# A change to a kernel

A Trainium2 kernel in raw Bass. Each change is traced through the code before it is run; then its result is given, and at the end why.

## The inputs

From the reference program:

~~~python
kernel_name = 'mk_macaron_d2_jaxref_r8_3e36d1'
~~~

The reference program's inputs, by name, type and shape:

~~~text
L0_attn_x: float32 [8, 256, 128]
L0_attn_Wqkv: float32 [384, 128]
L0_attn_Wout: float32 [128, 128]
L0_attn_bout: float32 [128]
L0_ffn_gate_w: float32 [128, 8]
L0_ffn_w1: float32 [8, 128, 512]
L0_ffn_w2: float32 [8, 512, 128]
L1_attn_W_q: float32 [128, 128]
L1_attn_b_q: float32 [128]
L1_attn_W_k: float32 [128, 128]
L1_attn_b_k: float32 [128]
L1_attn_W_v: float32 [128, 128]
L1_attn_b_v: float32 [128]
L1_attn_W_o: float32 [128, 128]
L1_attn_b_o: float32 [128]
L1_attn_rel_k_table: float32 [5, 8]
L1_attn_rel_v_table: float32 [5, 8]
L1_ffn_gate_W: float32 [8, 128]
L1_ffn_w1_e: float32 [8, 128, 512]
L1_ffn_w3_e: float32 [8, 128, 512]
L1_ffn_w2_e: float32 [8, 512, 128]
L1_ffn_w1_s: float32 [8, 128, 64]
L1_ffn_w3_s: float32 [8, 128, 64]
L1_ffn_w2_s: float32 [8, 64, 128]
~~~

## The kernel

This version passes the check below. Parts that the changes do not touch are left out, as marked.

~~~python
from contextlib import ExitStack
import numpy as np
import concourse.bass as bass
from concourse import mybir
FP32 = mybir.dt.float32
BF16 = mybir.dt.bfloat16
FP32R = mybir.dt.float32r
I32 = mybir.dt.int32
U32 = mybir.dt.uint32
ALU = mybir.AluOpType
ACT = mybir.ActivationFunctionType
AX = mybir.AxisListType
P = 128
B, S, D = 8, 256, 128
TPB = S // P
T = B * TPB
# ... lines 17 to 21 left out
GROUP = 4
# ... lines 23 to 25 left out
FETCHED = 12
SLOTS = 16
# ... lines 28 to 66 left out
        self.left = self.sb("probs_left", [P, T, E])
# ... lines 68 to 77 left out
        views, at = {}, 0
# ... lines 79 to 98 left out
        self.sem, self.base = net.shared(name)
        net.counts[name] = self.base + 16 * many
    def at(self, n):
        return self.base + 16 * n
class Chain:
    def __init__(self, eng, sem, base=0):
        self.eng, self.sem, self.base, self.n = eng, sem, base, 0
# ... lines 106 to 109 left out
    def then_wait(self, ins):
        self.eng.wait_ge(self.sem, self(ins))
class Tally:
    def __init__(self, net, name, per, turns=B):
        self.sem, self.base = net.shared(name)
        self.new = self.base == 0
        self.per = per
        net.counts[name] = self.base + turns * per
    def prime(self, eng):
        if self.new:
            eng.sem_inc(self.sem, 1)
    def at(self, n, k):
        return n * self.per + (self.base + k + 1)
class Spread:
    def __init__(self, net, name):
        self.net = net
# ... lines 126 to 131 left out
    def vector(self, dve, g):
        net, v = self.net, self.net.nc.vector
        tiles = range(g * GROUP, (g + 1) * GROUP)
# ... lines 135 to 144 left out
        at = slice(g * GROUP, (g + 1) * GROUP)
        v.tensor_scalar_add(net.vareps[:, at], net.mv[:, at, 1], EPS).then_inc(self.var_ready, 1)
    def gpsimd(self, pool, groups=range(T // GROUP)):
        net = self.net
        for g in groups:
            pool.wait_ge(self.var_ready, self.var_at + g + 1)
            at = slice(g * GROUP, (g + 1) * GROUP)
            net.nc.gpsimd.tensor_tensor(net.rstd[:, at], net.vareps[:, at], net.minus_half[:, at],
                                        ALU.pow).then_inc(self.rstd_ready, 1)
    def wait(self, dve, g):
        dve.wait_ge(self.rstd_ready, self.rstd_at + g + 1)
class Front:
    def __init__(self, net, name, gate_w, normed, early):
        self.net, self.gate_w, self.normed, self.early = net, gate_w, normed, early
        groups = T // GROUP - early
        self.spread = Spread(net, name)
# ... lines 161 to 184 left out
    def early_rows(self, pool, g):
        self.spread.gpsimd(pool, range(g, g + 1))
        self.spread.wait(pool, g)
# ... lines 188 to 191 left out
        net = self.net
# ... lines 193 to 199 left out
        net, nc = self.net, self.net.nc
# ... lines 201 to 204 left out
        net, at = self.net, self.columns(g)
# ... lines 206 to 214 left out
        net = self.net
        return net.nc.tensor.matmul(net.bank[7][:, t * E:(t + 1) * E], net.xnT[:, t * P:(t + 1) * P], self.gate_w,
                                    start=True, stop=True)
    def vector(self, dve, chain, unit):
        net, v = self.net, self.net.nc.vector
# ... lines 220 to 228 left out
        for g in range(first, groups):
            if g + 1 < groups:
                self.spread.vector(dve, g + 1)
            self.spread.wait(dve, g)
# ... lines 233 to 251 left out
        net, nc = self.net, self.net.nc
# ... lines 253 to 258 left out
        net = self.net
# ... lines 260 to 262 left out
        net = self.net
# ... lines 264 to 283 left out
    at = slice(t, t + 1)
    return ops.tensor_scalar(dst, net.x[:, at, :].rearrange("p a d -> p (a d)"), net.mv[:, at, 0],
                                       net.rstd[:, at], ALU.subtract, ALU.mult)
class ExpertChoice:
    def __init__(self, net, name, gate_w, w1, w2, loaded, weights=None, attention=None):
        self.net, self.gate_w, self.w1, self.w2, self.weights = net, gate_w, w1, w2, weights
        self.before = net.ready
# ... lines 291 to 303 left out
        self.turned = Tally(net, "choice_turned", 1, HALVES)
# ... lines 305 to 313 left out
        self.spread = Tally(net, "choice_spread", E // 2, pairs)
# ... lines 315 to 321 left out
        net.ready = (self.added.sem, self.added.at(pairs, 0))
# ... lines 323 to 338 left out
    def largest_logits(self, dve, h):
        net, v, at = self.net, self.net.nc.vector, self.tiles_of(h)
# ... lines 341 to 344 left out
        v.tensor_tensor(net.logit[:, at, :], lg, net.rmax[:, at].unsqueeze(2).to_broadcast([P, HALF, E]),
                        ALU.subtract).then_inc(self.logit.sem, 1)
    def probabilities(self, dve, h):
        net, v, at, chain = self.net, self.net.nc.vector, self.tiles_of(h), self.chains[h]
# ... lines 349 to 351 left out
        chain.then_wait(v.tensor_tensor(net.prob[:, at, :], net.prob[:, at, :],
                                        net.rsum[:, at].unsqueeze(2).to_broadcast([P, HALF, E]), ALU.mult))
# ... lines 354 to 356 left out
        net, v = self.net, self.net.nc.vector
# ... lines 358 to 360 left out
        net, v, chain = self.net, self.net.nc.vector, self.chains[h]
# ... lines 362 to 365 left out
    def positions(self, dve, h):
        net, v, chain = self.net, self.net.nc.vector, self.chains[h]
        chain(v.scalar_tensor_tensor(net.gateT[:, :], net.leftT[:, :], 0.0, net.probT[:, :], ALU.is_lt, ALU.mult))
# ... lines 369 to 371 left out
        chain.then_wait(v.tensor_tensor(net.posT[:, :], net.probT[:, :], net.leftT[:, :], ALU.mult))
        v.tensor_copy(net.posTb[h], net.posT[:, :]).then_inc(self.picked.sem, 1)
        assert chain.n == self.router_steps.per, chain.n
    def gates_and_positions(self, dve, h):
        net, v, at = self.net, self.net.nc.vector, self.tiles_of(h)
        dve.wait_ge(self.turned.sem, self.turned.at(h, 1))
# ... lines 378 to 382 left out
    def prime_vector(self, dve):
        for t in (self.xn, self.logit, self.router_steps, self.picked, self.routed, self.prepared,
                  self.spread, self.summed, self.added):
            t.prime(dve)
    def vector(self, dve):
        net, v = self.net, self.net.nc.vector
# ... lines 389 to 403 left out
        def prepare_tile(i, q):
# ... lines 405 to 408 left out
            v.tensor_tensor(net.pick[:, q, :, :], pos.unsqueeze(2).to_broadcast([P, E, CAP]),
                            net.numbers[:, :].unsqueeze(1).to_broadcast([P, E, CAP]), ALU.is_equal
# ... lines 411 to 415 left out
        def spread(i, e):
# ... lines 417 to 419 left out
            v.tensor_scalar(net.back[:, both, :], net.bank[6].rearrange("p (a k) -> p a k", a=2),
                            net.number_col[:, :], None, ALU.is_equal).then_inc(self.spread.sem, 1)
        def add(i, e):
# ... lines 423 to 425 left out
            for q in range(4):
                t = i * 4 + q
                at = slice(t, t + 1) if isinstance(t, int) else bass.ds(t, 1)
                z = net.bank[4 + q // 2][:, (q % 2) * D:(q % 2 + 1) * D]
                if e == 0:
                    ins = v.tensor_scalar(net.acc[:, q, :], z, net.gate[:, at, e], None, ALU.mult)
                else:
                    ins = v.scalar_tensor_tensor(net.acc[:, q, :], z, net.gate[:, at, e], net.acc[:, q, :],
                                                 ALU.mult, ALU.add)
# ... lines 435 to 455 left out
        def experts(i, more):
            for e in range(E + 2):
                if e < E and e % 2 == 0:
                    spread(i, e)
# ... lines 460 to 479 left out
            at = slice(i * 4, i * 4 + 4) if isinstance(i, int) else bass.ds(i * 4, 4)
            v.scalar_tensor_tensor(net.x[:, at, :], net.accb[:, :, :], 0.5, net.x[:, at, :], ALU.mult,
# ... lines 482 to 484 left out
        net, g = self.net, self.net.nc.gpsimd
# ... lines 486 to 497 left out
    def gpsimd(self, pool):
        self.split_rows(pool, 0)
        self.group_front(pool, 1, 0)
        self.group_front(pool, 1, 1)
        self.split_rows(pool, 1)
# ... lines 503 to 521 left out
        at = self.tiles_of(h)
# ... lines 523 to 525 left out
    def prime_scalar(self, act):
        for t in (self.xnT, self.exps, self.xgT, self.hidden, self.ycopied):
            t.prime(act)
    def scalar(self, act):
        net, nc = self.net, self.net.nc
# ... lines 531 to 572 left out
        net = self.net
# ... lines 574 to 581 left out
        net = self.net
# ... lines 583 to 589 left out
        net = self.net
        pe.wait_ge(self.router_steps.sem, self.router_steps.at(h, 5))
        pr = net.gate[:, self.tiles_of(h), :].rearrange("p t e -> p (t e)")
        for tt in range(TPB):
# ... lines 594 to 596 left out
    def turn_choice(self, pe, h):
        net = self.net
# ... lines 599 to 603 left out
        ins.then_inc(self.turned.sem, 1)
    def prime_tensor(self, pe):
        for t in (self.xnT_psum, self.logits, self.probT_psum, self.turned, self.gathered, self.bcast,
                  self.up, self.down, self.combined):
            t.prime(pe)
    def tensor(self, pe):
        net, nc, mm = self.net, self.net.nc, self.net.nc.tensor.matmul
# ... lines 611 to 620 left out
        def gather(i):
            pe.wait_ge(self.spread.sem, self.spread.at(i, 0))
# ... lines 623 to 633 left out
        def broadcast(i, e):
# ... lines 635 to 639 left out
            pe.wait_ge(self.spread.sem, self.spread.at(i, e // 2))
# ... lines 641 to 657 left out
        def combine(i, e):
            pe.wait_ge(self.ycopied.sem, self.ycopied.at(i, e + 1))
            pe.wait_ge(self.spread.sem, self.spread.at(i, e // 2 + 1))
# ... lines 661 to 692 left out
def choice_buffers(net):
# ... lines 694 to 697 left out
    net.shared_upper = net.late_rounded[:, net.choice_at + CHOICE_WORDS - 2 * F:]
    net.rowsels = v["row_selectors"].rearrange("r (i m) -> r i m", i=2)
    net.posTb = [v["pick_number_T_bf16"][:, h * S:(h + 1) * S] for h in range(HALVES)]
    net.posT = v["pick_number_T"]
    front = net.kv2[:, :, :, :, :].rearrange("p a b c d -> p (a b c d)"), net.xnT
    net.half_normed = [f[:, 0:HALF * D].rearrange("p (t d) -> p t d", t=HALF) for f in front]
    net.half_xnT = [f[:, HALF * D:2 * HALF * D] for f in front]
    net.probT, net.leftT, net.gateT = v["prob_T"], v["left_T"], v["gate_T"]
    net.pos = v["pick_number"].rearrange("p (t e) -> p t e", e=E)
    net.y = v["pick_results"].rearrange("p (a d) -> p a d", a=2)
    net.xnq = net.prod2[:, :, :, :].rearrange("p a b d -> p (a b) d")
    net.pick = net.xnT_upper.rearrange("p (q e k) -> p q e k", q=4, e=E)
    parts = net.xnT_lower[:, 0:2 * 4 * D].rearrange("p (i q d) -> p i q d", i=2, q=4)
    net.xnq_upper, net.xnq_lower = parts[:, 0], parts[:, 1]
    third = net.choice_at // 3
    net.back = net.late[:, third:2 * third].rearrange("p (a k) -> p a k", a=4)
    net.xgT = net.late[:, 2 * third:3 * third].rearrange("p (e b k) -> p e b k", e=E, b=2)
    net.numbers = net.sb("numbers_row", [P, CAP])
    net.number_col = net.sb("numbers_column", [P, 1])
    net.choice_steps = net.sem("choice_constants_steps")
    net.choice_const = net.sem("choice_constants_ready")
# ... lines 719 to 731 left out
        ins = g.affine_select(out=part, in_=part, compare_op=ALU.is_equal, fill=0.0, base=-2 * E * i,
                              pattern=[[-1, E], [-E, 2], [0, CAP]], channel_multiplier=1)
# ... lines 734 to 738 left out
    at = T * D
    net.normed_rows = v["normed"].rearrange("p (t d) -> p t d", t=T)
    net.back_rows = net.late[:, 0:T * TOP * D].rearrange("p (t k d) -> p t k d", t=T, k=TOP)
    after = T * D + 2 * 2 * P
    net.block_rows = net.late[:, after:after + FETCHED * D].rearrange("p (s d) -> p s d", s=FETCHED)
    net.block_T = net.late_rounded[:, at:at + 4 * P].rearrange("p (i s k) -> p i s k", i=2, s=2)
    net.at_row = v["at_row"].rearrange("p (s k) -> p s k", s=RING)
    net.in_block = v["in_block"].rearrange("p (c i b) -> p c i b", c=T * TOP, i=2)
    net.which_block = net.xnT[:, 0:T * TOP * BLOCKS].rearrange("p (c b) -> p c b", c=T * TOP)
    net.results = net.xnT[:, 0:SLOTS * D].rearrange("p (s d) -> p s d", s=SLOTS)
    net.hidden = net.hid[:, 0].rearrange("p (s f) k -> p s (f k)", s=2)
    net.hiddenT = net.hid[:, 1].rearrange("p (s f) k -> p s f k", s=2)
    net.place = net.sb("row_places", [P, T, TOP], U32)
    small = net.v[:, :, :, :].rearrange("p a b d -> p (a b d)")
    net.choice_gate = small[:, 0:32].rearrange("p (t k) -> p t k", k=TOP)
    net.choice_block = small[:, 32:64].rearrange("p (t k) -> p t k", k=TOP)
    net.choice_row = small[:, 64:96].rearrange("p (t k) -> p t k", k=TOP)
    net.choice_parts = small[:, 96:160].bitcast(U32).rearrange("p (i t k) -> p i t k", i=2, k=TOP)
    net.sorted = small[:, 160:160 + 2 * BLOCKS].rearrange("p (i b) -> p i b", i=2)
    net.source = small[:, 240:240 + BLOCKS].bitcast(U32)
    net.empty = small[:, 280:280 + BLOCKS]
    net.target = small[:, 320:320 + BLOCKS].bitcast(U32)
    net.chosen = net.sb("chosen_bf16", [P, T, E], BF16)
    net.blocks = net.sb("blocks_by_expert", [P, E])
    net.block_end = net.sb("block_ends", [P, E])
    net.expert_of = net.sb("expert_of_block", [1, BLOCKS], I32)
# ... lines 765 to 802 left out
class TokenChoice:
    def __init__(self, net, name, gate_w, w2, weights, expert=None):
# ... lines 805 to 829 left out
        self.turned = Tally(net, "tokens_turned", n, 1)
# ... lines 831 to 844 left out
    def sync(self, sp):
# ... lines 846 to 851 left out
        for slot, landed in enumerate(self.returned):
            sp.wait_ge(landed.sem, landed.at(len(range(slot, BLOCKS, SLOTS))))
# ... lines 854 to 858 left out
    def prime_vector(self, dve):
        for t in (self.front.xn, self.front.lower, self.front.logit, self.router_steps, self.selected, self.placed,
                  self.experts, self.gated, self.out, self.rows_lower, self.at_row, self.indexed, self.added):
            t.prime(dve)
    def vector(self, dve):
# ... lines 864 to 869 left out
        def gated(i):
            dve.wait_ge(self.act.sem, self.act.at(0, i + 1))
            dve.wait_ge(self.up.sem, self.up.at(0, 2 * i + 2))
            dve.wait_ge(self.turned.sem, self.turned.at(0, max(i - 1, 0)))
            v.tensor_tensor(net.hidden[:, i % 2, :], net.sil[:, i % 2, :], net.bank[2 + i % 2],
                            ALU.mult).then_inc(self.gated.sem, 1)
# ... lines 876 to 879 left out
        def out(i):
# ... lines 881 to 883 left out
            if kind == "shared":
                v.scalar_tensor_tensor(net.x[:, n, :], y, SHARED, net.x[:, n, :], ALU.mult,
                                       ALU.add).then_inc(self.out.sem, 1)
                return
            slot, turn = n % SLOTS, n // SLOTS
            if turn:
                dve.wait_ge(self.returned[slot].sem, self.returned[slot].at(turn))
            v.tensor_scalar(net.results[:, slot, :], y, net.sorted[:, 1, n:n + 1], None,
                            ALU.mult).then_inc(self.out.sem, 1)
# ... lines 893 to 900 left out
        def at_rows(r):
# ... lines 902 to 904 left out
            v.tensor_tensor(net.at_row[:, :, :], net.row_numbers[:, :].unsqueeze(1).to_broadcast([P, RING, P]),
                            row.unsqueeze(2).to_broadcast([P, RING, P]), ALU.is_equal).then_inc(self.at_row.sem, 1)
# ... lines 907 to 927 left out
        for g in range(groups):
# ... lines 929 to 934 left out
            if attention and g == 1:
                dve.wait_ge(*self.group_done(0))
                attention.spread.vector(dve, 0)
            if attention and g == 2:
                attention.spread.wait(dve, 0)
# ... lines 940 to 947 left out
    def token_choice(self, dve, chain, unit):
# ... lines 949 to 957 left out
        for t in range(T):
            ins = v.match_replace(net.left[:, t, :], net.top8[:, t, :], net.prob[:, t, :], TAKEN)
        chain.then_wait(ins)
        v.tensor_scalar(net.chosen[:, :, :], net.left[:, :, :], 0.0, None, ALU.is_lt).then_inc(self.selected.sem, 1)
        unit(0)
        taken = net.logit
        chain(v.tensor_scalar(taken[:, :, :], net.left[:, :, :], 0.0, None, ALU.is_lt))
        chain.then_wait(v.tensor_scalar(net.left[:, :, :], net.left[:, :, :], 0.0, 0.25, ALU.is_lt, ALU.mult))
        chain(v.tensor_tensor(net.gate[:, :, :], net.left[:, :, :], net.prob[:, :, :], ALU.mult))
# ... lines 967 to 970 left out
        chain.then_wait(v.tensor_tensor_scan(temp[1], net.resume[:, :, :].rearrange("p e t -> p (e t)"), temp[0], 0.0,
                                             ALU.mult, ALU.add))
        chain(v.tensor_tensor(by_expert[2], by_expert[1][:, :, T - 1:T].to_broadcast([P, E, T]),
                              net.block_sizes[:, :].unsqueeze(1).to_broadcast([P, E, T]), ALU.is_gt))
# ... lines 975 to 979 left out
        chain.then_wait(v.scalar_tensor_tensor(by_expert[0], net.blocks[:, :].unsqueeze(2).to_broadcast([P, E, T]),
                                               float(P), by_expert[0], ALU.mult, ALU.add))
# ... lines 982 to 984 left out
        chain.then_wait(v.tensor_tensor(by_tile[1], by_tile[1], taken[:, :, :], ALU.mult))
# ... lines 986 to 995 left out
        chain.then_wait(v.tensor_tensor(by_tile[2], by_tile[1], later[:, :].unsqueeze(2).to_broadcast([P, T, E]),
                                        ALU.is_equal))
        chain.then_wait(v.tensor_tensor(by_tile[2], by_tile[2], net.gate[:, :, :], ALU.mult))
# ... lines 999 to 1002 left out
    def in_blocks(self, dve, chain, r):
        net, v = self.net, self.net.nc.vector
        at, every = slice(r * RING, (r + 1) * RING), [P, RING, BLOCKS]
        flat = lambda c: c[:, :, :].rearrange("p t k -> p (t k)")[:, at].unsqueeze(2).to_broadcast(every)
        chain.then_wait(v.tensor_tensor(net.which_block[:, at, :], net.block_numbers[:, :].unsqueeze(1).to_broadcast(every),
                                        flat(net.choice_block), ALU.is_equal))
        v.tensor_tensor(net.in_block[:, at, 0, :], net.which_block[:, at, :], flat(net.choice_number), ALU.mult)
        v.tensor_tensor(net.in_block[:, at, 1, :], net.which_block[:, at, :], flat(net.choice_gate),
                        ALU.mult).then_inc(self.placed.sem, 1)
    def block_experts(self, dve, chain):
        net, v = self.net, self.net.nc.vector
        after = net.accb[0:1, :, :].rearrange("p a d -> p (a d)")[:, 0:BLOCKS * E].rearrange("p (n e) -> p n e", e=E)
        chain.then_wait(v.tensor_tensor(after, net.block_numbers[0:1, :].unsqueeze(2).to_broadcast([1, BLOCKS, E]),
                                        net.block_end[0:1, :].unsqueeze(1).to_broadcast([1, BLOCKS, E]), ALU.is_ge))
        number = net.acc[0:1, 0, 0:BLOCKS]
        chain.then_wait(v.reduce_sum(number, after, AX.X))
        v.tensor_scalar(net.expert_of[:, :], number, float(E - 1), float(F), ALU.min,
                        ALU.mult).then_inc(self.experts.sem, 1)
    def block_sources(self, dve, chain):
# ... lines 1022 to 1026 left out
        chain(v.tensor_scalar(net.empty[:, :], choice, 0.0, float(NOWHERE), ALU.is_equal, ALU.mult))
# ... lines 1028 to 1031 left out
    def gpsimd(self, pool):
        net, g = self.net, self.net.nc.gpsimd
        self.front.spread.gpsimd(pool, range(self.front.early, T // GROUP))
        def fetch(b):
            slot = b % FETCHED
            if b >= FETCHED:
                pool.wait_ge(self.rowsT.sem, self.rowsT.at(0, b - FETCHED + 1))
            source = bass.IndirectOffsetOnAxis(ap=net.source[:, b:b + 1], axis=0)
            g.indirect_dma_start(net.block_rows[:, slot, :], None, self.token_rows, source
                                 ).then_inc(self.fetched[slot].sem, 16)
        for landed in self.stored:
            pool.wait_ge(landed.sem, landed.at(1))
        pool.wait_ge(self.indexed.sem, self.indexed.at(0, 1))
        for b in range(FETCHED):
            fetch(b)
        for b in range(BLOCKS):
            slot = b % SLOTS
            pool.wait_ge(self.out.sem, self.out.at(0, self.first_block + b + 1))
            target = bass.IndirectOffsetOnAxis(ap=net.target[:, b:b + 1], axis=0)
            g.indirect_dma_start(self.result_rows, target, net.results[:, slot, :], None,
                                 bounds_check=T * P * TOP - 1, oob_is_err=False).then_inc(self.returned[slot].sem, 16)
            if b + FETCHED < BLOCKS:
                fetch(b + FETCHED)
    def prime_scalar(self, act):
        for t in (self.front.xnT, self.front.exps, self.act, self.hidT, self.rows_upper):
            t.prime(act)
    def scalar(self, act):
# ... lines 1059 to 1066 left out
        def hidden_T(i):
            act.wait_ge(self.turned.sem, self.turned.at(0, i + 1))
# ... lines 1069 to 1089 left out
    def prime_tensor(self, pe):
        for t in (self.front.xnT_psum, self.front.logits, self.counted, self.up, self.turned, self.down, self.rowsT,
                  self.moved):
            t.prime(pe)
    def tensor(self, pe):
# ... lines 1095 to 1136 left out
        def turn_rows(b):
            slot = b % FETCHED
            pe.wait_ge(self.fetched[slot].sem, self.fetched[slot].at(b // FETCHED + 1))
            pe.wait_ge(self.rows_lower.sem, self.rows_lower.at(0, b))
            nc.tensor.transpose(net.bank[7][:, 0:P], net.block_rows[:, slot, :],
                                net.ident[:, :]).then_inc(self.rowsT.sem, 1)
        def turn_hidden(i):
# ... lines 1144 to 1148 left out
            ins.then_inc(self.turned.sem, 1)
# ... lines 1150 to 1196 left out
class Attention:
    def __init__(self, net, name, rel, w, tokens=None):
        self.net, self.name, self.rel, self.w = net, name, rel, w
# ... lines 1200 to 1204 left out
        self.pairs = ((0, 0), (1, 0), (1, 1)) if rel else ((0, 0), (1, 1))
        self.units = [(qt, kt, u) for qt, kt in self.pairs for u in range(2)]
        nu = len(self.units)
        self.units_first = sum(1 for qt, _, _ in self.units if qt == 0)
        self.spread = Spread(net, name)
# ... lines 1210 to 1213 left out
        self.proj_read = Tally(net, "attn_proj_read", 2)
# ... lines 1215 to 1218 left out
        self.qkT = Tally(net, "attn_qkT", 4)
        self.a_scored = Tally(net, "attn_a_scored", nu)
        self.amax = Tally(net, "attn_amax", nu)
        self.mparts = Tally(net, "attn_mparts", 1)
        self.qTb = Tally(net, "attn_qTb", 2)
# ... lines 1224 to 1226 left out
        self.special = Tally(net, "attn_special", 1)
        self.pspecial = Tally(net, "attn_pspecial", 1)
        self.attended = Tally(net, "attn_attended", 2)
        self.oT_psum = Tally(net, "attn_oT_psum", 1)
        self.oT = Tally(net, "attn_oT", 1)
# ... lines 1232 to 1241 stand in the diff
    def permute(self, copy, dst, src, back=False):
        if self.rel:
            return copy(dst[:, 0:S], src[:, 0:S])
        for tt in range(TPB):
            runs = ((slice(tt * P, tt * P + 120), slice(tt * 120, tt * 120 + 120)),
# ... lines 1247 to 1254 left out
    def turns(self, eng, first, step):
        first()
        for n in range(B):
            step(n, n % 2, n + 1 < B, n + 2 < B)
# ... lines 1259 to 1267 left out
    def prime_vector(self, dve):
        for t in (self.xn, self.proj_read, self.parts, self.stacks, self.amax, self.mparts, self.special, self.attended,
                  self.added, self.vready, self.front_steps, self.max_steps, self.back_steps):
            t.prime(dve)
    def vector(self, dve):
# ... lines 1273 to 1275 left out
        if not self.begun:
            self.spread.vector(dve, 0)
            self.spread.wait(dve, 0)
        def project(n, b, tt, chain):
            dve.wait_ge(self.proj.sem, self.proj.at(n, tt + 1))
            main, shifted = self.projected(n, tt)
            if self.rel:
                chain(v.tensor_tensor(net.qk[:, tt, :], main[:, 0:2 * D], net.add_far[:, 0:2 * D], ALU.add))
                chain(v.tensor_tensor(net.v[:, b, tt, :], main[:, 2 * D:3 * D], net.add_far[:, 2 * D:3 * D], ALU.add))
                chain(v.tensor_tensor(net.kv2[:, b, tt, 0, :], main[:, D:3 * D], net.add_self[:, :], ALU.add))
                v.tensor_tensor(net.kv2[:, b, tt, 1, :], shifted[:, 0:2 * D], net.add_prev[:, :],
                                ALU.add).then_inc(self.proj_read.sem, 1)
            else:
                chain(v.tensor_copy(net.qk[:, tt, :], main[:, 0:2 * D]))
                v.tensor_copy(net.v[:, b, tt, :], main[:, 2 * D:3 * D]).then_inc(self.proj_read.sem, 1)
        def split(n, b, chain, between=lambda: None, then=lambda: None):
            dve.wait_ge(self.proj_read.sem, self.proj_read.at(n, 2))
            chain.then_wait(v.tensor_copy(net.part[:, 0], net.qk[:, :, :]))
            chain.then_wait(v.tensor_tensor(net.rest[:, :, :], net.qk[:, :, :], net.part[:, 0], ALU.subtract))
# ... lines 1295 to 1300 left out
            for tt in range(TPB):
                slots = net.qs[:, b, tt, :, 0:48].rearrange("p h (s d) -> p h s d", d=HD)
                for i, (first, many) in enumerate(SPLIT_Q):
                    q = net.part[:, i, tt, 0:D].rearrange("p (h d) -> p h d", d=HD).unsqueeze(2)
                    v.tensor_copy(slots[:, :, first:first + many, :], q.to_broadcast([P, H, many, HD]))
                slots = net.ks[:, tt, :, 0:48].rearrange("p h (s d) -> p h s d", d=HD)
                for i, first, many, step in SPLIT_K:
                    k = net.part[:, i, tt, D:2 * D].rearrange("p (h d) -> p h d", d=HD).unsqueeze(2)
                    ins = v.tensor_copy(slots[:, :, first:first + (many - 1) * step + 1:step, :],
                                        k.to_broadcast([P, H, many, HD]))
                ins.then_inc(self.stacks.sem, 1)
        def special_scores(n, b, chain):
# ... lines 1313 to 1322 stand in the diff
            chain.then_wait(v.tensor_scalar(sp[:, 0, 1, :], sp[:, 0, 1, :], net.first_row[:, :], None, ALU.add))
        def special_values(n, b, chain):
            sp = net.sp[:, b]
            dve.wait_ge(self.pspecial.sem, self.pspecial.at(n, 1))
            if self.rel:
                for tt in range(TPB):
                    v2 = net.kv2[:, b, tt, :, D:2 * D].rearrange("p b (h d) -> p b h d", d=HD)
                    ins = v.tensor_tensor(net.prod2[:, tt, :, :].rearrange("p b (h d) -> p b h d", d=HD), v2,
                                          sp[:, tt, :, :].unsqueeze(3).to_broadcast([P, 2, H, HD]), ALU.mult)
# ... lines 1332 to 1335 left out
            else:
                chain.then_wait(v.tensor_scalar(net.spsum[:, :, :], sp[:, :, 0, :], 12.0, None, ALU.mult))
        def largest(n, a):
            qt, kt, u = self.units[a]
            dve.wait_ge(self.a_scored.sem, self.a_scored.at(n, a + 1))
            out = net.mx[:, int(kt != qt), qt, :].rearrange("p (j r) -> p r j", r=2)[:, :, 4 * u:4 * u + 4]
            v.reduce_max(out, net.scores[:, 0].rearrange("p r (j k) -> p r j k", j=4), AX.X).then_inc(self.amax.sem, 1)
        def maximum(n, b, chain):
# ... lines 1344 to 1346 left out
            if self.rel:
# ... lines 1348 to 1352 left out
            v.tensor_scalar(net.mneg[:, :, :], m, -1.0, None, ALU.mult)
            mrow = [net.qs[:, b, :, :, 48 + i] for i in range(3)]
            chain.then_wait(v.tensor_scalar(mrow[0], m, -1.0, None, ALU.mult))
# ... lines 1356 to 1358 left out
            if self.rel:
                ins = v.tensor_tensor(sp, sp, net.mneg[:, :, :].unsqueeze(2).to_broadcast([P, TPB, 2, H]), ALU.add)
# ... lines 1361 to 1363 left out
        def finish(n, qt, chain):
            dve.wait_ge(self.pv_tokens.sem, self.pv_tokens.at(n, qt + 1))
            pv = net.bank[6 + qt].rearrange("p (h s) -> p h s", s=VS)
            den = net.den[:, qt, :]
            chain.then_wait(v.tensor_tensor(den, pv[:, :, HD], net.spsum[:, qt, :], ALU.add))
            chain.then_wait(v.reciprocal(den, den))
            o = net.att[:, qt, :].rearrange("p (h d) -> p h d", d=HD)
            src = pv[:, :, 0:HD]
            if self.rel:
                chain.then_wait(v.tensor_tensor(o, src, net.prod2[:, qt, 0, :].rearrange("p (h d) -> p h d", d=HD),
                                                ALU.add))
                src = o
            v.tensor_tensor(o, src, den.unsqueeze(2).to_broadcast([P, H, HD]),
                            ALU.mult).then_inc(self.attended.sem, 1)
        def add(n):
            dve.wait_ge(self.y.sem, self.y.at(n, 1))
            dve.wait_ge(self.biased.sem, self.biased.at(n, 1))
            at = slice(n * TPB, (n + 1) * TPB) if isinstance(n, int) else bass.ds(n * TPB, TPB)
# ... lines 1382 to 1384 left out
        def values(n, b):
            if isinstance(n, int) and n == 0:
# ... lines 1387 to 1395 left out
        def first():
            if not self.begun:
                self.normalise(dve, 0)
            front = chain_of(self.front_steps, 0)
            dve.wait_ge(net.att_const, 1)
            for g in range(1, 3):
                self.spread.vector(dve, g)
# ... lines 1403 to 1407 left out
            assert front.n == self.front_steps.per, front.n
            self.spread.vector(dve, T // GROUP - 1)
            project_and_maximise(0, 0)
            values(0, 0)
            self.spread.wait(dve, T // GROUP - 1)
        def project_and_maximise(n, b, with_max=True, with_front=True, then=lambda: None, late=lambda: None):
            most = len(self.units)
            if with_front:
                front = chain_of(self.front_steps, n + 1)
            maxima = iter(range(most))
            def some(many):
                for _ in range(many if with_max else 0):
# ... lines 1420 to 1422 left out
            if with_front:
                project(n + 1, 1 - b, 0, front)
            some(1)
            if with_front:
# ... lines 1427 to 1430 left out
                assert front.n == self.front_steps.per, front.n
            for a in maxima if with_max else ():
                largest(n, a)
            then()
            if with_max:
# ... lines 1436 to 1438 left out
        def step(n, b, with_max, with_front):
            back = chain_of(self.back_steps, n)
            if with_front:
                self.normalise(dve, n + 2)
            special_values(n, b, back)
            if self.follow and n in (B - 4, B - 3):
                k = n - (B - 4)
                dve.wait_ge(self.added.sem, self.added.at(2 * k + 1, 1))
                self.follow.statistics(dve, 0, k)
            if self.follow and n == B - 1:
# ... lines 1449 to 1452 left out
            late = (lambda: None) if isinstance(n, int) and n == 0 else (lambda: add(n - 1))
            def then():
                if self.follow and n == B - 1:
                    self.follow.best_eight(dve, 0, range(3, 6))
                finish(n, 0, back)
                if self.follow and n == B - 1:
                    self.follow.best_eight(dve, 0, range(6, 7))
                finish(n, 1, back)
            project_and_maximise(n + 1, 1 - b, with_max, with_front, then, late)
            if with_max:
                values(n + 1, 1 - b)
            assert back.n == self.back_steps.per, back.n
            if self.follow and n == B - 1:
                self.follow.best_eight(dve, 0, range(7, 8))
                self.follow.positions(dve, 0)
            if not with_max:
                add(n)
        self.turns(dve, first, step)
# ... lines 1471 to 1477 stand in the diff
                self.follow.group_front(pool, 0, 0)
            xt = net.x[:, n * TPB:(n + 1) * TPB, :]
# ... lines 1480 to 1485 stand in the diff
    def prime_scalar(self, act):
        for t in (self.xnT, self.qkT, self.qTb, self.exps, self.pspecial, self.pvT, self.oT):
            t.prime(act)
    def scalar(self, act):
        net, nc = self.net, self.net.nc
        def normed(n):
            act.wait_ge(self.xnT_psum.sem, self.xnT_psum.at(n, 1))
            self.permute(nc.scalar.copy, net.xnTb[:, 1:1 + S], net.bank[4][:, 0:S]).then_inc(self.xnT.sem, 1)
        def stacked(n, b, groups):
            for g in groups:
# ... lines 1496 to 1503 stand in the diff
        def special(n, b):
            act.wait_ge(self.special.sem, self.special.at(n, 1))
            sp = net.sp[:, b] if self.rel else net.sp[:, b, :, 0, :]
            nc.scalar.activation(sp, sp, ACT.Exp).then_inc(self.pspecial.sem, 1)
        def exponentials(n):
            for i in range(len(self.units)):
# ... lines 1510 to 1512 left out
                if i == self.units_first:
                    by_head(n, 0)
                if self.follow and n == B - 2 and i < 2:
                    self.follow.copy_group(act, 0, i)
            by_head(n, 1)
        def by_head(n, qt):
            act.wait_ge(self.pv.sem, self.pv.at(n, (self.units_first, len(self.units))[qt]))
            nc.scalar.copy(net.pvT[:, qt, :], net.bank[6 + qt]).then_inc(self.pvT.sem, 1)
        def turned(n):
            act.wait_ge(self.oT_psum.sem, self.oT_psum.at(n, 1))
            self.permute(nc.scalar.copy, net.oT[:, :], net.bank[5][:, S:2 * S], back=True).then_inc(self.oT.sem, 1)
        def first():
            for n in range(2):
# ... lines 1526 to 1539 stand in the diff
            if not with_max:
                turned(n)
        self.turns(act, first, step)
    def prime_tensor(self, pe):
        for t in (self.xnT_psum, self.proj, self.stackT, self.stackTm, self.a_scored, self.b_scored, self.pv,
                  self.pv_tokens, self.oT_psum, self.y):
            t.prime(pe)
    def tensor(self, pe):
        net, nc, mm = self.net, self.net.nc, self.net.nc.tensor.matmul
        w = self.w
# ... lines 1550 to 1562 stand in the diff
                    ins = mm(net.scores[:, slot, r, jj * P:(jj + 1) * P], left[rows, 4 * u + jj, :],
                             right[rows, 4 * u + jj, :], start=not mask, stop=(not mask or jj == 3),
                             skip_group_check=True)
            return ins
        def turn_normed(n):
            pe.wait_ge(self.xn.sem, self.xn.at(n, 1))
            pe.wait_ge(self.qkT.sem, self.qkT.at(n, 0))
# ... lines 1570 to 1572 left out
        def project(n, tt):
            pe.wait_ge(self.xnT.sem, self.xnT.at(n, 1))
            main, shifted = self.projected(n, tt)
            pe.wait_ge(self.proj_read.sem, self.proj_read.at(n, tt if n else 0))
            ins = mm(main[:, 0:3 * D], net.xnTb[:, 1 + tt * P:1 + (tt + 1) * P], w["qkv"],
                     start=True, stop=True)
            if self.rel:
                if tt == 0 and not (isinstance(n, int) and n < 3):
# ... lines 1581 to 1589 left out
        def stacks(n, b, groups):
            for g in groups:
                if g % 2 == 0:
                    pe.wait_ge(self.stacks.sem, self.stacks.at(n, g // 2 + 1))
                if g == 0:
                    pe.wait_ge(self.proj_read.sem, self.proj_read.at(n, 2))
                if g == 1 and not (isinstance(n, int) and n < 3):
                    pe.wait_ge(self.added.sem, self.added.at(n - 3, 1))
                if g >= 2:
                    pe.wait_ge(self.qkT.sem, self.qkT.at(n, g - 1))
                src = (net.qs[:, b, 0], net.ks[:, 0], net.qs[:, b, 1], net.ks[:, 1])[g]
# ... lines 1601 to 1614 stand in the diff
            pe.wait_ge(self.mparts.sem, self.mparts.at(n, 1))
            pe.wait_ge(self.attended.sem, self.attended.at(n, 0))
            for tt in range(TPB):
                turn_stack(net.qs[:, b, tt], net.bankb[6 + tt]).then_inc(self.stackTm.sem, 1)
        def values(n, b, i):
            qt, kt, u = self.units[i]
# ... lines 1621 to 1623 left out
            first = i == 0 or self.units[i - 1][0] != qt
            for jj in range(4):
                for r in range(2):
                    h = 2 * (4 * u + jj) + r
                    rows, cols = slice(32 * (h % 4), 32 * (h % 4) + VS), slice(h // 4 * P, (h // 4 + 1) * P)
                    ins = mm(net.bank[6 + qt][rows, cols], net.vaug[:, kt, h, :],
                             net.pT[:, i % 2, r, jj * P:(jj + 1) * P], start=(first and jj < 2),
                             stop=(kt == qt and u == 1 and jj >= 2), skip_group_check=True)
            ins.then_inc(self.pv.sem, 1)
        def by_token(n, qt):
            pe.wait_ge(self.pvT.sem, self.pvT.at(n, qt + 1))
            for c in range(H // 4):
                ins = nc.tensor.transpose(net.bank[6 + qt][:, c * P:(c + 1) * P], net.pvT[:, qt, c * P:(c + 1) * P],
                                          net.ident[:, :])
            ins.then_inc(self.pv_tokens.sem, 1)
        def turn_attended(n):
            pe.wait_ge(self.attended.sem, self.attended.at(n, 2))
            if not (isinstance(n, int) and n + 2 >= B):
                pe.wait_ge(self.qkT.sem, self.qkT.at(n + 2, 4))
            for tt in range(TPB):
                ins = nc.tensor.transpose(net.bank[5][:, S + tt * P:S + (tt + 1) * P], net.att[:, tt, :],
                                          net.ident[:, :])
            ins.then_inc(self.oT_psum.sem, 1)
        def output(n):
            pe.wait_ge(self.oT.sem, self.oT.at(n, 1))
            for tt in range(TPB):
                y = net.bank[5][:, S + tt * D:S + (tt + 1) * D]
                ins = mm(y, net.oT[:, tt * P:(tt + 1) * P], w["out"], start=True, stop=True)
            ins.then_inc(self.y.sem, 1)
        def first():
            turn_normed(0)
            project(0, 0)
            project(0, 1)
            stacks(0, 0, range(4))
            turn_normed(1)
            for a in range(nu):
                query_scores(0, 0, a)
# ... lines 1661 to 1679 stand in the diff
                query_scores(n + 1, 1 - b, 1)
            if with_front:
                project(n + 2, 1)
            for i in range(nu):
                if i + 1 < nu:
                    key_scores(n, b, i + 1)
                values(n, b, i)
                if with_max and i + 2 < nu:
                    query_scores(n + 1, 1 - b, i + 2)
                if self.follow and n == B - 2 and i == 0:
                    pe.wait_ge(self.added.sem, self.added.at(n - 1, 1))
                    self.follow.turn_group(pe, 0, 1)
                if i == self.units_first:
                    by_token(n, 0)
            if with_front:
                stacks(n + 2, b, (0, 1))
            by_token(n, 1)
            if with_front:
# ... lines 1698 to 1706 stand in the diff
                self.follow.turn_choice(pe, 0)
        self.turns(pe, first, step)
def attention_buffers(net):
    sb = net.sb
    net.xnTb = sb("normed_T_batch", [P, 1 + S])
    block, lower = net.sb_twice("attention_front", [P, 9 * S])
    v = net.carve(block, dict(q_k=(P, TPB * 2 * D, FP32), bf16_parts=(P, 3 * TPB * 2 * D, BF16),
                              split_rest=(P, TPB * 2 * D, FP32), special_products=(P, TPB * 2 * D, FP32)))
    net.qk = v["q_k"].rearrange("p (t c) -> p t c", t=TPB)
    net.part = v["bf16_parts"].rearrange("p (i t c) -> p i t c", i=3, t=TPB)
    net.rest = v["split_rest"].rearrange("p (t c) -> p t c", t=TPB)
    net.prod = v["special_products"].rearrange("p (t a d) -> p t a d", t=TPB, a=2)
# ... lines 1719 to 1724 left out
    net.kv2, upper = net.sb_twice("kv_self_and_previous", [P, 2, TPB, 2, 2 * D])
# ... lines 1726 to 1732 left out
    net.qT = net.hid[:, 0].rearrange("p a b -> p (a b)").bitcast(BF16).rearrange("p (t u k) -> p t u k", t=TPB, k=P)
# ... lines 1734 to 1736 left out
    net.kT = net.late[:, stacks:3 * stacks].bitcast(BF16).rearrange("p (b t u k) -> p b t u k", b=2, t=TPB, k=P)
# ... lines 1738 to 1755 left out
def attention_constants(net, block_gpsimd):
# ... lines 1757 to 1780 left out
    chain.then_wait(g.tensor_scalar(far[:, 0:D], net.bias[:, 0:D], SCALE, None, ALU.mult))
    for kv in range(2):
        b = net.bias[:, (1 + kv) * D:(2 + kv) * D].rearrange("p (h d) -> p h d", d=HD)
        for row, dst in ((0, far[:, (1 + kv) * D:(2 + kv) * D]), (1, net.add_prev[:, kv * D:(kv + 1) * D]),
                         (2, net.add_self[:, kv * D:(kv + 1) * D])):
            ins = g.tensor_tensor(dst.rearrange("p (h d) -> p h d", d=HD), b,
                                  net.table[:, kv, row, :].unsqueeze(1).to_broadcast([P, H, HD]), ALU.add)
    for q in (net.wqkv0[:, 0:D], net.wqkv1[:, 0:D]):
        ins = g.tensor_scalar(q, q, SCALE, None, ALU.mult)
    chain.then_wait(ins)
def attention_mask(net, dve):
# ... lines 1792 to 1795 left out
    for tt in range(TPB):
        v.tensor_copy(net.ks[:, tt, :, MASKED], patches.unsqueeze(1).to_broadcast([P, H, 7]))
        for b in range(2):
            ins = v.tensor_scalar(net.qs[:, b, tt, :, MASKED], patches.unsqueeze(1).to_broadcast([P, H, 7]), -1.0,
                                  -NEG, ALU.add, ALU.mult)
# ... lines 1801 to 1804 left out
def build(nc, x, l0_qkv, l0_out, l0_bout, l1_q, l1_k, l1_v, l1_bq, l1_bk, l1_bv, l1_out, l1_bout, rel_k, rel_v,
          l0_gate, l0_w1, l0_w2, l1_gate, l1_w1, l1_w3, l1_w2, l1_s1, l1_s3, l1_s2, out, stages=range(6)):
    with ExitStack() as ctx:
# ... lines 1808 to 1830 left out
        patched = dict(qkv=net.wqkv0[:, :], out=l0_wout[:, :], bias=l0_bias[:, :], loaded=(att_loaded, 4 * 16),
                       mask=(None, None), maskT=(None, None))
        causal = dict(qkv=net.wqkv1[:, :], out=l1_wout[:, :], bias=l1_bias[:, :], loaded=(att_loaded, 4 * 16),
                      mask=((slice(P - 1, P), net.causal[:, 0, P - 1:P]), (slice(0, P), net.causal[:, 1, :])),
# ... lines 1835 to 1850 left out
        first_attention = next((stage for stage in made if isinstance(stage, Attention)), None)
        block = ctx.enter_context(nc.Block())
        @block.sync
        def _(sp):
# ... lines 1855 to 1866 left out
            for i, b in enumerate((l1_bq, l1_bk, l1_bv)):
                sp.dma_start(net.bias[:, i * D:(i + 1) * D], row(b).to_broadcast([P, D])).then_inc(net.biases, 16)
            for i, t in enumerate((rel_k, rel_v)):
                sp.dma_start(net.table[:, i, :, :].rearrange("p r d -> p (r d)"),
                             row(t.rearrange("r d -> (r d)")[0:3 * HD]).to_broadcast([P, 3 * HD])
# ... lines 1872 to 1874 left out
            sp.dma_start(l0_bias[:, :], row(l0_bout).to_broadcast([P, D])).then_inc(att_loaded, 16)
            sp.dma_start(l1_bias[:, :], row(l1_bout).to_broadcast([P, D])).then_inc(att_loaded, 16)
# ... lines 1877 to 1882 left out
            tokens = [stage for stage in made if isinstance(stage, TokenChoice)]
# ... lines 1884 to 1892 left out
        def _(pool):
# ... lines 1894 to 1900 left out
            made[0].split_steps.prime(pool)
# ... lines 1902 to 1907 left out
            for stage in made[1:]:
                stage.gpsimd(pool)
                if isinstance(stage, ExpertChoice):
# ... lines 1911 to 1939 left out
def kernel(**inputs):
# ... lines 1941 to 1949 left out
    out = nc.dram_tensor("out_x", (B, S, D), FP32, kind="ExternalOutput").ap()
# ... lines 1951 to 1953 left out
~~~

## The check

Each version is built for the chip and then run in the instruction-level simulator with its race detector on. The run must end, and the outputs must be finite and agree with the reference within bounds. A version can fail by a data race, a semaphore race, a deadlock, NaN or inf, wrong values, a read of memory that it has not written, or a refusal by the build. The simulator fills memory that was never written with NaN and refuses most reads of bytes that still belong to an earlier tile.

## Change 1, to the kernel above

~~~diff
--- before.py
+++ after.py
@@ -1232,10 +1232,12 @@
         self.y = Tally(net, "attn_y", 1)
         self.added = Tally(net, "attn_added", 1)
         self.biased = Tally(net, "attn_biased", 1)
-        self.front_steps = Tally(net, "attn_front_steps", 12 if rel else 5)
+        self.front_steps = Tally(net, "attn_front_steps", 11 if rel else 5)
         self.max_steps = Tally(net, "attn_max_steps", 6 if rel else 4)
         self.back_steps = Tally(net, "attn_back_steps", 9 if rel else 5)
         self.vready = Tally(net, "attn_vready", 1)
+        if rel:
+            self.products = Tally(net, "attn_products", 1)
         self.pvT = Tally(net, "attn_pvT", 2)
         self.pv_tokens = Tally(net, "attn_pv_tokens", 2)
         net.ready = (self.added.sem, self.added.at(B, 0))
@@ -1313,10 +1315,7 @@
             if not self.rel:
                 return
             sp = net.sp[:, b]
-            for tt in range(TPB):
-                ins = v.tensor_tensor(net.prod[:, tt, :, :], net.kv2[:, b, tt, :, 0:D],
-                                      net.qk[:, tt, 0:D].unsqueeze(1).to_broadcast([P, 2, D]), ALU.mult)
-            chain.then_wait(ins)
+            dve.wait_ge(self.products.sem, self.products.at(n, 1))
             chain.then_wait(v.reduce_sum(
                 sp.rearrange("p a b h -> p (a b h)"),
                 net.prod[:, :, :, :].rearrange("p a b (h d) -> p (a b h) d", d=HD), AX.X))
@@ -1471,7 +1470,20 @@
     def gpsimd(self, pool):
         net, g = self.net, self.net.nc.gpsimd
         self.biased.prime(pool)
-        self.spread.gpsimd(pool)
+        def products(n, b):
+            pool.wait_ge(self.proj_read.sem, self.proj_read.at(n, 2))
+            for tt in range(TPB):
+                ins = g.tensor_tensor(net.prod[:, tt, :, :], net.kv2[:, b, tt, :, 0:D],
+                                      net.qk[:, tt, 0:D].unsqueeze(1).to_broadcast([P, 2, D]), ALU.mult)
+            ins.then_inc(self.products.sem, 1)
+        if self.rel:
+            self.products.prime(pool)
+            self.spread.gpsimd(pool, range(3))
+            products(0, 0)
+            self.spread.gpsimd(pool, range(3, T // GROUP))
+            products(1, 1)
+        else:
+            self.spread.gpsimd(pool)
         pool.wait_ge(*self.w["loaded"])
         for n in range(B):
             if self.follow and n == B - 1:
@@ -1480,6 +1492,8 @@
             pool.wait_ge(self.xn.sem, self.xn.at(n, 1))
             g.tensor_tensor(xt, xt, self.w["bias"].unsqueeze(1).to_broadcast([P, TPB, D]),
                             ALU.add).then_inc(self.biased.sem, 1)
+            if self.rel and n + 2 < B:
+                products(n + 2, n % 2)
         if self.follow:
             self.follow.group_front(pool, 0, 1)
             pool.wait_ge(self.stacks.sem, self.stacks.at(B - 1, 2))
@@ -1496,8 +1510,8 @@
                 dst = (net.qT[:, 0], net.kT[:, b, 0], net.qT[:, 1], net.kT[:, b, 1])[g]
                 act.wait_ge(self.stackT.sem, self.stackT.at(n, g + 1))
                 nc.scalar.copy(dst.rearrange("p j t -> p (j t)"), net.bankb[4 + g % 2]).then_inc(self.qkT.sem, 1)
-        def shifted_queries(n):
-            for tt in range(TPB):
+        def shifted_queries(n, tiles):
+            for tt in tiles:
                 act.wait_ge(self.stackTm.sem, self.stackTm.at(n, tt + 1))
                 nc.scalar.copy(net.qTm[:, tt].rearrange("p j t -> p (j t)"), net.bankb[6 + tt]
                                ).then_inc(self.qTb.sem, 1)
@@ -1526,14 +1540,15 @@
                 normed(n)
                 stacked(n, n, range(4))
         def step(n, b, with_max, with_front):
+            if not (isinstance(n, int) and n == 0):
+                turned(n - 1)
             special(n, b)
             if self.follow and n == B - 1:
                 self.follow.exponentials(act, 0)
-            shifted_queries(n)
-            if not (isinstance(n, int) and n == 0):
-                turned(n - 1)
+            shifted_queries(n, (0,))
             if with_front:
                 normed(n + 2)
+            shifted_queries(n, (1,))
             exponentials(n)
             if with_front:
                 stacked(n + 2, b, range(4))
@@ -1550,13 +1565,14 @@
         nu = len(self.units)
         pe.wait_ge(net.att_const, 1)
         pe.wait_ge(*w["loaded"])
-        def score(slot, left, right, u, mask):
+        def score(slot, left, right, u, mask, operands=lambda: None):
             for r in range(2 if mask else 0):
                 bank = net.scores[:, slot, r, :]
                 cols, m = mask
                 out = bank.rearrange("p (j k) -> p j k", j=4)[:, :, cols]
                 mm(out, net.identb[:, :], m.unsqueeze(1).to_broadcast([P, 4, m.shape[1]]), start=True, stop=False,
                    skip_group_check=True)
+            operands()
             for jj in range(4):
                 for r in range(2):
                     rows = slice(64 * r, 64 * r + 64)
@@ -1601,14 +1617,15 @@
                 turn_stack(src, net.bankb[4 + g % 2]).then_inc(self.stackT.sem, 1)
         def query_scores(n, b, a):
             qt, kt, u = self.units[a]
-            if a == 0:
-                pe.wait_ge(self.qkT.sem, self.qkT.at(n, 4))
+            def turned():
+                if a == 0:
+                    pe.wait_ge(self.qkT.sem, self.qkT.at(n, 4))
             pe.wait_ge(self.amax.sem, self.amax.at(n, a))
-            score(0, net.qT[:, qt], net.kT[:, b, kt], u, w["mask"][kt == qt]).then_inc(self.a_scored.sem, 1)
+            score(0, net.qT[:, qt], net.kT[:, b, kt], u, w["mask"][kt == qt], turned).then_inc(self.a_scored.sem, 1)
         def key_scores(n, b, i):
             qt, kt, u = self.units[i]
-            if i == 0:
-                pe.wait_ge(self.qTb.sem, self.qTb.at(n, 2))
+            if i in (0, self.units_first):
+                pe.wait_ge(self.qTb.sem, self.qTb.at(n, qt + 1))
             pe.wait_ge(self.exps.sem, self.exps.at(n, i))
             score(1, net.kT[:, b, kt], net.qTm[:, qt], u, w["maskT"][kt == qt]).then_inc(self.b_scored.sem, 1)
         def shifted_queries(n, b):
@@ -1661,19 +1678,18 @@
                 if a < TPB:
                     project(1, a)
             stacks(1, 1, range(4))
+            query_scores(1, 1, 0)
             shifted_queries(0, 0)
         def step(n, b, with_max, with_front):
-            if with_max:
-                query_scores(n + 1, 1 - b, 0)
             if with_front:
                 turn_normed(n + 2)
+            if not (isinstance(n, int) and n == 0):
+                output(n - 1)
             if self.follow and n == B - 1:
                 self.follow.turn_probabilities(pe, 0)
             key_scores(n, b, 0)
             if self.follow and n == B - 2:
                 self.follow.turn_group(pe, 0, 0)
-            if not (isinstance(n, int) and n == 0):
-                output(n - 1)
             if with_front:
                 project(n + 2, 0)
             if with_max:
@@ -1698,9 +1714,11 @@
                 stacks(n + 2, b, (2, 3))
             if self.follow and n == B - 2:
                 self.follow.router_logits(pe, 0)
+            turn_attended(n)
+            if with_front:
+                query_scores(n + 2, b, 0)
             if with_max:
                 shifted_queries(n + 1, 1 - b)
-            turn_attended(n)
             if not with_max:
                 output(n)
             if self.follow and n == B - 1:
~~~

### Trace

1. Hunks in order.
- `front_steps` goes from 12 to 11 for `rel`, and a `products` Tally is added.
- `special_scores` drops two DVE multiplies into `net.prod` and waits on `products`.
- Pool gains `products(n, b)`, which reads `kv2[:, b]` and `qk` and writes `prod`. The `rel` spread is split into groups 0..2 and then 3. The bias loop gains `products(n + 2, n % 2)`.
- ACT `shifted_queries` takes tiles. `turned(n - 1)` moves first, and `normed(n + 2)` sits between the two tiles.
- PE `score` gets an `operands` hook after the mask matmuls. `key_scores` waits per tile of `qTb`.
- PE `output(n - 1)` moves before `key_scores(n, b, 0)`. `turn_attended(n)` moves ahead of `shifted_queries(n + 1)`. `query_scores(·, 0)` moves one step earlier.

2. Chain count. In `rel`, `project` chains 3 operations per tile, so 6. The non-rel total is 5, with one chained operation per tile, which leaves 3 for `split`. `special_scores` now has the `reduce_sum` and the `first_row` add, so 2. 6 + 3 + 2 = 11, and `assert front.n == self.front_steps.per` holds.

3. Products semaphore. `prime` gives 1, batch 0 raises it to 2, and DVE waits `at(0, 1)` = 0 + (0 + 0 + 1 + 1) = 2. Batch 7 waits for 9. Pool issues batches 0 and 1 up front, then n = 0..5 gives 2..7, making 8 increments plus the prime. Pool alone increments. Only the second tile's multiply increments; each Q7 core runs its share in queue order and completion needs all eight, so it covers the first as well.

4. Are the operands of `products` written? `kv2[:, b, tt, 1]` is the last DVE operation of `project` and carries `proj_read`; `qk` and `kv2[..., 0, :]` precede it on DVE. `pool.wait_ge(self.proj_read.sem, self.proj_read.at(n, 2))` therefore follows both tiles, because the Trainium skill gives VectorE a strict FIFO queue, and `split` reads `qk` behind the same wait. All operands are fp32 SBUF of shape [P, 2, D], legal for GpSimd. Batch parity: n + 2 with `n % 2`, and batches 0 and 1 with 0 and 1, agree with `turns`.

5. Can DVE overwrite `qk` for batch 3 while Pool multiplies batch 2? `special_scores(2)` belongs to the front chain of batch 2, and it waits for products 2 before DVE reaches `project(3, ...)`. `kv2[:, b]` is rewritten two batches later. Can Pool overwrite `prod` too early? products(3) needs both `proj_read` increments of batch 3, which DVE issues after the `then_wait` of the batch 2 `reduce_sum`. Both directions close.

6. Pool order at the start. DVE `first` issues statistics for groups 1 and 2, then the front of batch 0, whose `special_scores(0)` waits for products 0. Pool needs only groups 0..2 before that. Group 3 statistics follow on DVE with `self.spread.vector(dve, T // GROUP - 1)`, before batch 1 is projected, and Pool serves group 3 before products 1. Leaving the spread unsplit would have made a cycle; the split avoids it.

7. Pool order in the loop. Products 4 (n = 2) delays `biased(3)`. DVE needs `biased(3)` in `add(3)`, issued in step 4, while batch 4 is projected in step 2. No circular wait.

8. ACT against PE, step 3. PE: `turn_normed(5)` needs `xn(5)` (DVE `normalise` opens step 3) and `qkT.at(5, 0)`, finished in ACT step 2. `output(2)` needs `oT(2)`. ACT opens with `turned(2)`, whose `oT_psum(2)` PE issued at the end of step 2 after `attended(2, 2)`. Then come `special(3)`, tile 0, `normed(5)` and tile 1. None waits for a later PE instruction: both `stackTm(3)` transposes precede step 3 on PE.

9. Tile waits. `units_first` is 2 in both variants. `key_scores` i = 0 waits `qTb.at(n, 1)` and i = 2 waits `at(n, 2)`. Units 0 and 1 use `qTm[:, 0]` and the rest use tile 1. `values` with i = 0 and 1 writes bank 6, already copied. Bank 7 is first written by `values` i = 2, issued after `key_scores` i = 2.

10. Could `project(n + 2, tt)` hit bank 7 while ACT still copies tile 1 from it? `xnT(n + 2)` now precedes that copy, so nothing else orders the two. The body of `projected` is left out. The printed waits indicate its steady banks: tile 1 waits `proj_read.at(n, 1)`, meaning both tiles share storage. Tile 0 in `rel` waits `added(n - 3)`, meaning bank 5, where y lies. Stack g = 0, into bank 4, waits `proj_read.at(n, 2)`. This points to banks 4 and 5, disjoint from 7, but it is inferred.

11. Early query scores. `first` does batch 1 unit 0, and step n does batch n + 2 for n = 0..5, so batches 2..7. `query_scores(n + 1, 1 - b, 1)` and the loop do the rest, each once. For `query_scores(2, 0, 0)`, `amax.at(2, 0)` frees banks 0 and 1 before the mask matmul; `qkT.at(2, 4)` precedes the operand matmuls. At a stage's start the mask matmul writes after PE has waited for the DVE stacks and `qkT` up to 2, so earlier readers on those queues are finished.

12. `turn_attended` now precedes the `mparts` wait. It writes bank 5 upper. Is the old y still being read at n = 6, with no stack wait? `attended(6, 2)` comes from `finish`. At n = 7 there was never a `shifted_queries` wait to help, so the omitted `late()` call must precede `then()` there, and the call site is shared. For n = 1..5 the `added` wait in `stacks` g = 1 closes it too.

13. Bank 5 with `follow` at n = 6. `turn_group(pe, 0, 1)` may fill it, and ACT `copy_group` reads it before `by_head(6, 1)`. That feeds `pvT`, `by_token`, `finish` and `attended(6, 2)`, so `turn_attended(6)` is behind the copy. `turn_probabilities` at n = 7 now follows `output(6)`. Its bank is left out; bank 5 would already have met ACT's read of `oT_psum` in the old order, so it lies elsewhere.

14. Weighing. No count, cycle or overwrite fails in the printed lines. The riskiest new access is Pool reading the single-buffered `qk`; `dve.wait_ge(self.products.sem, self.products.at(n, 1))` closes it. The remaining doubt is the omitted bank choice of step 10. The forecast is a pass.

Verdict before the run: it passes the check (chance of passing: 85 in 100).

### Result

The version passed the check.

## Why change 1 passed

A near version deadlocked:

~~~text
DeadlockException: Deadlock detected!
simulate(): machine quiescent with 49 timeline(s) still parked — deadlock:
  core 0 I-108: parked on SemWait { wait: SyncWait { sync_type: semaphore, id: 183, ant_name: Some("front_xn"), wait_mode: sem_ge_imm, wait_value: Some(3), wait_reg: None }, receive_overhead_ns: 0 }
  core 0 I-12940: parked on SemWait { wait: SyncWait { sync_type: semaphore, id: 162, ant_name: Some("attn_amax"), wait_mode: sem_ge_imm, wait_value: Some(34), wait_reg: None }, receive_overhead_ns: 29 }
[cut]
~~~

From that version to this one:

~~~diff
--- before.py
+++ after.py
@@ -1237,5 +1237,6 @@
         self.back_steps = Tally(net, "attn_back_steps", 9 if rel else 5)
         self.vready = Tally(net, "attn_vready", 1)
-        self.products = Tally(net, "attn_products", 1)
+        if rel:
+            self.products = Tally(net, "attn_products", 1)
         self.pvT = Tally(net, "attn_pvT", 2)
         self.pv_tokens = Tally(net, "attn_pv_tokens", 2)
@@ -1470,5 +1471,4 @@
         net, g = self.net, self.net.nc.gpsimd
         self.biased.prime(pool)
-        self.products.prime(pool)
         def products(n, b):
             pool.wait_ge(self.proj_read.sem, self.proj_read.at(n, 2))
@@ -1478,4 +1478,5 @@
             ins.then_inc(self.products.sem, 1)
         if self.rel:
+            self.products.prime(pool)
             self.spread.gpsimd(pool, range(3))
             products(0, 0)
~~~

The easiest place to break is the base of the new semaphore. `Tally` takes its base from `net.shared(name)` and at once books `net.counts[name] = self.base + turns * per`, whether or not anyone increments. `prime` acts only when the base is 0. This rule comes from the code.

The line that keeps it right is `if rel:` before `self.products = Tally(net, "attn_products", 1)`. Only the `rel` attention constructs it, so its base is 0, its prime gives 1, and batch 0 waits for 2, which Pool's first increment reaches.

In the near version the non-`rel` attention also booked 8 turns, primed the semaphore to 1 and incremented nothing more. The `rel` stage then had base 8: `special_scores(0)` waits for 0 + 8 + 1 + 1 = 10, while Pool's products(0) gives 2. Products(1) needs a projection that DVE never reaches.

The message fits. `attn_amax` 34 is base 32 (8 batches of 4 units) plus 1 + 1: `query_scores(0, 0, 1)` of the `rel` stage, waiting for a maximum that DVE issues after `special_scores(0)`. The printed message does not show the `attn_products` wait itself, so that link is likely. The `front_xn` wait is likely downstream.

On a chip. No chip run of this version is shown, and a pass in the simulator leaves that open.

The trace in hindsight. The forecast was right. Steps 3, 5 and 6 carry it: increments against waits, `qk` and `prod` reuse, and the split of the spread. Step 3 computed with base 0, which is the true value, but never asked why it is 0 when two attention stages share names; the risk shown by the near version was left unexamined.

Step 10 inferred the banks of `projected`, step 11 took the score banks as given, step 12 guessed where `late()` is called, and step 13 guessed the bank of `turn_probabilities`. The pass shows that the simulator found no race in these places; it does not confirm the guessed banks.

To carry over. When a change adds a counter whose base is shared by name across stages, check that every stage which constructs it also makes all the increments it books, and that the stage which primes it is the one with base 0.
